# Pacing of the row-gather DMAs on the GpSimd queue, and the share of edge groups served from the typed tables

A Trainium2 kernel in raw Bass, reviewed for correctness before it was run.

## The reference

~~~python
import numpy as np
import jax
import jax.numpy as jnp
def _softmax(x, axis=-1):
    return jax.nn.softmax(x, axis=axis)
def _gelu(x):
    return jax.nn.gelu(x, approximate=True)
def _silu(x):
    return jax.nn.silu(x)
def _sigmoid(x):
    return jax.nn.sigmoid(x)
def _layernorm(x, axis=-1, eps=1e-05):
    m = jnp.mean(x, axis=axis, keepdims=True)
    v = jnp.var(x, axis=axis, keepdims=True)
    return (x - m) / jnp.sqrt(v + eps)
def _scatter_add(tgt, idx, src, axis=0):
    return tgt.at[idx].add(src)
def _segment_sum(src, seg, n):
    return jax.ops.segment_sum(src, seg, n)
kernel_name = 'mk_gnn_preln_d4_gnn_r16_87b0ba'
def setup_inputs(seed: int=0):
    np.random.seed(seed)
    _w = jnp.asarray
    def _rec_inputs():
        import jax
        import jax.numpy as jnp
        _gk = jax.random.key(seed)
        x = 0.0001712 + 1 * jax.random.normal(jax.random.fold_in(_gk, 1), (6250, 16), jnp.float32)
        _s = jax.random.randint(jax.random.fold_in(_gk, 2), (100000,), 0, 6250, jnp.int32)
        _d = jax.random.randint(jax.random.fold_in(_gk, 3), (100000,), 0, 6250, jnp.int32)
        _loop = jnp.arange(6250, dtype=jnp.int32)
        src = jnp.concatenate([_s, _d, _loop])
        dst = jnp.concatenate([_d, _s, _loop])
        _o = jnp.argsort(dst, stable=True)
        src = src[_o]
        dst = dst[_o]
        edge_attr_16 = -0.00010739 + 0.99994 * jax.random.normal(jax.random.fold_in(_gk, 12), (206250, 16), jnp.float32)
        edge_type_8 = jax.random.randint(jax.random.fold_in(_gk, 14), (206250,), 0, 8, jnp.int32)
        edge_type_90 = jax.random.randint(jax.random.fold_in(_gk, 15), (206250,), 0, 90, jnp.int32)
        return (x, src, dst, edge_attr_16, edge_type_8, edge_type_90)
    x, src, dst, edge_attr_16, edge_type_8, edge_type_90 = _rec_inputs()
    def _L0_gnn_setup():
        import jax, jax.numpy as jnp
        import numpy as np
        N = 3125
        E = 25000
        IN_CH = 16
        SLOPE = 0.01
        def leaky(v):
            return jnp.where(v > 0, v, SLOPE * v)
        def gcn_conv(x, src, dst, W, b, n):
            h = x @ W
            deg = jnp.zeros((n,), x.dtype).at[dst].add(1.0) + 1.0
            dinv = jax.lax.rsqrt(deg)
            norm = dinv[src] * dinv[dst]
            agg = jax.ops.segment_sum(h[src] * norm[:, None], dst, num_segments=n)
            agg = agg + h * (dinv * dinv)[:, None]
            return agg + b
        key = jax.random.key(seed)
        ks = jax.random.split(key, 24)
        def w(k, i, o):
            return jax.random.normal(k, (i, o), jnp.float32) / np.sqrt(i)
        inp = {'x': jax.random.normal(ks[0], (N, IN_CH), jnp.float32), 'edge_index': jax.random.randint(ks[1], (2, E), 0, N, jnp.int64), 'enc_W0': w(ks[2], IN_CH, 64), 'enc_b0': jnp.zeros((64,), jnp.float32), 'enc_W1': w(ks[3], 64, 128), 'enc_b1': jnp.zeros((128,), jnp.float32), 'enc_W2': w(ks[4], 128, 64), 'enc_b2': jnp.zeros((64,), jnp.float32), 'lat_W0': w(ks[5], 64, 32), 'lat_b0': jnp.zeros((32,), jnp.float32), 'lat_W1': w(ks[6], 32, 3), 'lat_b1': jnp.zeros((3,), jnp.float32), 'dfc_W0': w(ks[7], 3, 32), 'dfc_b0': jnp.zeros((32,), jnp.float32), 'dfc_W1': w(ks[8], 32, 64), 'dfc_b1': jnp.zeros((64,), jnp.float32), 'dec_W0': w(ks[9], 64, 128), 'dec_b0': jnp.zeros((128,), jnp.float32), 'dec_W1': w(ks[10], 128, 64), 'dec_b1': jnp.zeros((64,), jnp.float32), 'dec_W2': w(ks[11], 64, IN_CH), 'dec_b2': jnp.zeros((IN_CH,), jnp.float32)}
        return inp
    _L0_gnn_all = _L0_gnn_setup()
    _L0_gnn_in = {k: v for k, v in _L0_gnn_all.items() if k in ('enc_W0', 'enc_b0', 'enc_W1', 'enc_b1', 'enc_W2', 'enc_b2', 'lat_W0', 'lat_b0', 'lat_W1', 'lat_b1', 'dfc_W0', 'dfc_b0', 'dfc_W1', 'dfc_b1', 'dec_W0', 'dec_b0', 'dec_W1', 'dec_b1', 'dec_W2', 'dec_b2')}
    del _L0_gnn_all
    def _L1_gnn_setup():
        import jax, jax.numpy as jnp
        import numpy as np
        N_NODES = 6250
        N_EDGES = 62500
        MSG_DIM = 16
        HID_DIM = 16
        N_EDGE_TYPE = 8
        key = jax.random.key(seed)
        ks = jax.random.split(key, 9)
        features = jax.random.normal(ks[0], (N_NODES, HID_DIM), dtype=jnp.float32)
        edge_src = jax.random.randint(ks[1], (N_EDGES,), 0, N_NODES, dtype=jnp.int32)
        edge_dst = jax.random.randint(ks[2], (N_EDGES,), 0, N_NODES, dtype=jnp.int32)
        edge_type = jax.random.randint(ks[3], (N_EDGES,), 0, N_EDGE_TYPE, dtype=jnp.int32)
        edge_emb = jax.random.normal(ks[4], (N_EDGE_TYPE, MSG_DIM * HID_DIM), dtype=jnp.float32) * 0.1
        s = 1.0 / np.sqrt(HID_DIM)
        w_ih = jax.random.uniform(ks[5], (3 * HID_DIM, MSG_DIM), minval=-s, maxval=s, dtype=jnp.float32)
        w_hh = jax.random.uniform(ks[6], (3 * HID_DIM, HID_DIM), minval=-s, maxval=s, dtype=jnp.float32)
        b_ih = jax.random.uniform(ks[7], (3 * HID_DIM,), minval=-s, maxval=s, dtype=jnp.float32)
        b_hh = jax.random.uniform(ks[8], (3 * HID_DIM,), minval=-s, maxval=s, dtype=jnp.float32)
        return {'features': features, 'edge_src': edge_src, 'edge_dst': edge_dst, 'edge_type': edge_type, 'edge_emb': edge_emb, 'w_ih': w_ih, 'w_hh': w_hh, 'b_ih': b_ih, 'b_hh': b_hh}
    _L1_gnn_all = _L1_gnn_setup()
    _L1_gnn_in = {k: v for k, v in _L1_gnn_all.items() if k in ('edge_emb', 'w_ih', 'w_hh', 'b_ih', 'b_hh')}
    del _L1_gnn_all
    def _L2_gnn_setup():
        import jax, jax.numpy as jnp
        import numpy as np
        N_NODES = 62500
        key = jax.random.key(seed)
        k1, k2, k3 = jax.random.split(key, 3)
        x = jax.random.normal(k1, (N_NODES, 16), dtype=jnp.float32)
        edge_index = jax.random.randint(k2, (2, 250000), 0, N_NODES, dtype=jnp.int64)
        W = jax.random.normal(k3, (16, 16), dtype=jnp.float32) * (1.0 / np.sqrt(16.0))
        b = jnp.zeros((16,), dtype=jnp.float32)
        return {'x': x, 'edge_index': edge_index, 'W': W, 'b': b}
    _L2_gnn_all = _L2_gnn_setup()
    _L2_gnn_in = {k: v for k, v in _L2_gnn_all.items() if k in ('W', 'b')}
    del _L2_gnn_all
    def _L3_gnn_setup():
        import jax, jax.numpy as jnp
        import numpy as np
        N, E, IN, OUT, R, B = (3125, 50000, 16, 16, 90, 30)
        key = jax.random.key(seed)
        ks = jax.random.split(key, 9)
        h = jax.random.normal(ks[0], (N, IN), dtype=jnp.float32)
        he = jax.random.normal(ks[1], (E, IN), dtype=jnp.float32)
        Ws = jax.random.normal(ks[2], (OUT, IN), dtype=jnp.float32) * 0.1
        Wa = jax.random.normal(ks[3], (1, 3 * OUT), dtype=jnp.float32) * 0.1
        weight = jax.random.normal(ks[4], (B, IN, OUT), dtype=jnp.float32) * 0.1
        w_comp = jax.random.normal(ks[5], (R, B), dtype=jnp.float32) * 0.1
        src = jax.random.randint(ks[6], (E,), 0, N)
        dst = jax.random.randint(ks[7], (E,), 0, N)
        rel_type = jax.random.randint(ks[8], (E,), 0, R)
        return {'h': h, 'he': he, 'Ws': Ws, 'Wa': Wa, 'weight': weight, 'w_comp': w_comp, 'src': src, 'dst': dst, 'rel_type': rel_type}
    _L3_gnn_all = _L3_gnn_setup()
    _L3_gnn_in = {k: v for k, v in _L3_gnn_all.items() if k in ('Ws', 'Wa', 'weight', 'w_comp')}
    del _L3_gnn_all
    return {'x': x, 'src': src, 'dst': dst, 'edge_attr_16': edge_attr_16, 'edge_type_8': edge_type_8, 'edge_type_90': edge_type_90, 'L0_gnn_enc_W0': _L0_gnn_in['enc_W0'], 'L0_gnn_enc_b0': _L0_gnn_in['enc_b0'], 'L0_gnn_enc_W1': _L0_gnn_in['enc_W1'], 'L0_gnn_enc_b1': _L0_gnn_in['enc_b1'], 'L0_gnn_enc_W2': _L0_gnn_in['enc_W2'], 'L0_gnn_enc_b2': _L0_gnn_in['enc_b2'], 'L0_gnn_lat_W0': _L0_gnn_in['lat_W0'], 'L0_gnn_lat_b0': _L0_gnn_in['lat_b0'], 'L0_gnn_lat_W1': _L0_gnn_in['lat_W1'], 'L0_gnn_lat_b1': _L0_gnn_in['lat_b1'], 'L0_gnn_dfc_W0': _L0_gnn_in['dfc_W0'], 'L0_gnn_dfc_b0': _L0_gnn_in['dfc_b0'], 'L0_gnn_dfc_W1': _L0_gnn_in['dfc_W1'], 'L0_gnn_dfc_b1': _L0_gnn_in['dfc_b1'], 'L0_gnn_dec_W0': _L0_gnn_in['dec_W0'], 'L0_gnn_dec_b0': _L0_gnn_in['dec_b0'], 'L0_gnn_dec_W1': _L0_gnn_in['dec_W1'], 'L0_gnn_dec_b1': _L0_gnn_in['dec_b1'], 'L0_gnn_dec_W2': _L0_gnn_in['dec_W2'], 'L0_gnn_dec_b2': _L0_gnn_in['dec_b2'], 'L1_gnn_edge_emb': _L1_gnn_in['edge_emb'], 'L1_gnn_w_ih': _L1_gnn_in['w_ih'], 'L1_gnn_w_hh': _L1_gnn_in['w_hh'], 'L1_gnn_b_ih': _L1_gnn_in['b_ih'], 'L1_gnn_b_hh': _L1_gnn_in['b_hh'], 'L2_gnn_W': _L2_gnn_in['W'], 'L2_gnn_b': _L2_gnn_in['b'], 'L3_gnn_Ws': _L3_gnn_in['Ws'], 'L3_gnn_Wa': _L3_gnn_in['Wa'], 'L3_gnn_weight': _L3_gnn_in['weight'], 'L3_gnn_w_comp': _L3_gnn_in['w_comp']}
def reference(x, src, dst, edge_attr_16, edge_type_8, edge_type_90, L0_gnn_enc_W0, L0_gnn_enc_b0, L0_gnn_enc_W1, L0_gnn_enc_b1, L0_gnn_enc_W2, L0_gnn_enc_b2, L0_gnn_lat_W0, L0_gnn_lat_b0, L0_gnn_lat_W1, L0_gnn_lat_b1, L0_gnn_dfc_W0, L0_gnn_dfc_b0, L0_gnn_dfc_W1, L0_gnn_dfc_b1, L0_gnn_dec_W0, L0_gnn_dec_b0, L0_gnn_dec_W1, L0_gnn_dec_b1, L0_gnn_dec_W2, L0_gnn_dec_b2, L1_gnn_edge_emb, L1_gnn_w_ih, L1_gnn_w_hh, L1_gnn_b_ih, L1_gnn_b_hh, L2_gnn_W, L2_gnn_b, L3_gnn_Ws, L3_gnn_Wa, L3_gnn_weight, L3_gnn_w_comp):
    import jax
    import jax.numpy as jnp
    def _L0_gnn_ref(x, edge_index, enc_W0, enc_b0, enc_W1, enc_b1, enc_W2, enc_b2, lat_W0, lat_b0, lat_W1, lat_b1, dfc_W0, dfc_b0, dfc_W1, dfc_b1, dec_W0, dec_b0, dec_W1, dec_b1, dec_W2, dec_b2):
        import jax, jax.numpy as jnp
        import numpy as np
        N = 3125
        E = 25000
        IN_CH = 16
        SLOPE = 0.01
        def leaky(v):
            return jnp.where(v > 0, v, SLOPE * v)
        def gcn_conv(x, src, dst, W, b, n):
            h = x @ W
            deg = jnp.zeros((n,), x.dtype).at[dst].add(1.0) + 1.0
            dinv = jax.lax.rsqrt(deg)
            norm = dinv[src] * dinv[dst]
            agg = jax.ops.segment_sum(h[src] * norm[:, None], dst, num_segments=n)
            agg = agg + h * (dinv * dinv)[:, None]
            return agg + b
        src, dst = (edge_index[0], edge_index[1])
        n = x.shape[0]
        h = leaky(gcn_conv(x, src, dst, enc_W0, enc_b0, n))
        h = leaky(gcn_conv(h, src, dst, enc_W1, enc_b1, n))
        h = leaky(gcn_conv(h, src, dst, enc_W2, enc_b2, n))
        h = leaky(h @ lat_W0 + lat_b0)
        h = h @ lat_W1 + lat_b1
        h = leaky(h @ dfc_W0 + dfc_b0)
        h = leaky(h @ dfc_W1 + dfc_b1)
        h = leaky(gcn_conv(h, src, dst, dec_W0, dec_b0, n))
        h = leaky(gcn_conv(h, src, dst, dec_W1, dec_b1, n))
        h = leaky(gcn_conv(h, src, dst, dec_W2, dec_b2, n))
        return jnp.tanh(h)
    def _L1_gnn_ref(features, edge_src, edge_dst, edge_type, edge_emb, w_ih, w_hh, b_ih, b_hh):
        import jax, jax.numpy as jnp
        import numpy as np
        N_NODES = 6250
        N_EDGES = 62500
        MSG_DIM = 16
        HID_DIM = 16
        N_EDGE_TYPE = 8
        n_nodes = features.shape[0]
        A = edge_emb[edge_type].reshape(-1, MSG_DIM, HID_DIM)
        h_src = features[edge_src]
        msg = jnp.einsum('emh,eh->em', A, h_src)
        m = jax.ops.segment_sum(msg, edge_dst, num_segments=n_nodes)
        gi = m @ w_ih.T + b_ih
        gh = features @ w_hh.T + b_hh
        i_r, i_z, i_n = jnp.split(gi, 3, axis=-1)
        h_r, h_z, h_n = jnp.split(gh, 3, axis=-1)
        r = jax.nn.sigmoid(i_r + h_r)
        z = jax.nn.sigmoid(i_z + h_z)
        n = jnp.tanh(i_n + r * h_n)
        h_new = (1.0 - z) * n + z * features
        return h_new
    def _L2_gnn_ref(x, edge_index, W, b):
        import jax, jax.numpy as jnp
        import numpy as np
        N_NODES = 62500
        n = x.shape[0]
        row, col = (edge_index[0], edge_index[1])
        h = x @ W
        deg = jax.ops.segment_sum(jnp.ones_like(col, dtype=h.dtype), col, num_segments=n) + 1.0
        dinv = jax.lax.rsqrt(deg)
        norm = dinv[row] * dinv[col]
        msgs = h[row] * norm[:, None]
        agg = jax.ops.segment_sum(msgs, col, num_segments=n)
        out = agg + h * (dinv * dinv)[:, None] + b
        return out
    def _L3_gnn_ref(h, he, Ws, Wa, weight, w_comp, src, dst, rel_type):
        import jax, jax.numpy as jnp
        import numpy as np
        N, E, IN, OUT, R, B = (3125, 50000, 16, 16, 90, 30)
        n_nodes, in_dim = h.shape
        num_bases, _, out_dim = weight.shape
        num_rels = w_comp.shape[0]
        V = weight.reshape(in_dim, num_bases, out_dim)
        W_rel = jnp.matmul(w_comp, V).reshape(num_rels, in_dim, out_dim)
        h_src = h[src]
        z_src = h_src @ Ws.T
        z_dst = h[dst] @ Ws.T
        z_e = he @ Ws.T
        e = jnp.concatenate([z_src, z_e, z_dst], axis=1) @ Wa.T
        msg = jnp.einsum('ei,eio->eo', h_src, W_rel[rel_type]) * e
        h_out = jax.ops.segment_sum(msg, dst, num_segments=n_nodes)
        return h_out
    edge_index = jnp.stack([src, dst])
    h = jnp.maximum(_layernorm(x, axis=-1), 0.0)
    x = x + _L0_gnn_ref(h, edge_index, L0_gnn_enc_W0, L0_gnn_enc_b0, L0_gnn_enc_W1, L0_gnn_enc_b1, L0_gnn_enc_W2, L0_gnn_enc_b2, L0_gnn_lat_W0, L0_gnn_lat_b0, L0_gnn_lat_W1, L0_gnn_lat_b1, L0_gnn_dfc_W0, L0_gnn_dfc_b0, L0_gnn_dfc_W1, L0_gnn_dfc_b1, L0_gnn_dec_W0, L0_gnn_dec_b0, L0_gnn_dec_W1, L0_gnn_dec_b1, L0_gnn_dec_W2, L0_gnn_dec_b2)
    h = jnp.maximum(_layernorm(x, axis=-1), 0.0)
    x = x + _L1_gnn_ref(h, src, dst, edge_type_8, L1_gnn_edge_emb, L1_gnn_w_ih, L1_gnn_w_hh, L1_gnn_b_ih, L1_gnn_b_hh)
    h = jnp.maximum(_layernorm(x, axis=-1), 0.0)
    x = x + _L2_gnn_ref(h, edge_index, L2_gnn_W, L2_gnn_b)
    h = jnp.maximum(_layernorm(x, axis=-1), 0.0)
    x = x + _L3_gnn_ref(h, edge_attr_16, L3_gnn_Ws, L3_gnn_Wa, L3_gnn_weight, L3_gnn_w_comp, src, dst, edge_type_90)
    return x
_drawn_inputs = setup_inputs
def setup_inputs(seed=0):
    import zlib
    import numpy as np
    out = dict(_drawn_inputs(seed))
    spreads = {'L0_gnn_enc_b0': (0.0, 0.8),
     'L0_gnn_enc_b1': (0.0, 0.8),
     'L0_gnn_enc_b2': (0.0, 2.0),
     'L0_gnn_lat_b0': (0.0, 2.0),
     'L0_gnn_lat_b1': (0.0, 1.204),
     'L0_gnn_dfc_b0': (0.0, 1.157),
     'L0_gnn_dfc_b1': (0.0, 1.253),
     'L0_gnn_dec_b0': (0.0, 0.8),
     'L0_gnn_dec_b1': (0.0, 0.282),
     'L0_gnn_dec_b2': (0.0, 0.8),
     'L2_gnn_b': (0.0, 0.1)}
    factors = {'L0_gnn_enc_W0': 3.242,
     'L0_gnn_enc_W1': 5.829,
     'L0_gnn_lat_W0': 3.206,
     'L1_gnn_b_hh': 2.74}
    for name, (base, spread) in spreads.items():
        noise = np.random.default_rng([zlib.crc32(name.encode()), seed]).standard_normal(out[name].shape)
        drawn = base * np.exp(spread * noise) if base else spread * noise
        out[name] = jnp.asarray(drawn.astype(out[name].dtype))
    for name, factor in factors.items():
        out[name] = (out[name] * factor).astype(out[name].dtype)
    return out
~~~

## The kernel before

This version passed the check below.

Parts that the change does not touch are left out, as marked.

~~~python
import concourse.bass as bass
from concourse import mybir
from contextlib import ExitStack
F32, BF16, F16, I32, U32 = mybir.dt.float32, mybir.dt.bfloat16, mybir.dt.float16, mybir.dt.int32, mybir.dt.uint32
FP8, U8 = mybir.dt.float8e4, mybir.dt.uint8
ALU = mybir.AluOpType
ACT = mybir.ActivationFunctionType
AX = mybir.AxisListType
P = 128
N, E, F = 6250, 206250, 16
NT = -(-N // P)
NP = NT * P
SUP = 8
BODY = 2 * SUP
ITS = -(-E // (P * BODY))
ET = ITS * BODY
EP = ET * P
SG = ET // SUP
SE = SUP * P
MROWS = NP + 2 * 64
R8, R90 = 8, 90
CH = 448
NCH = NP // CH
RING = 4
TG = 7
EPS = 1e-5
SLOPE = 0.01
WIN = 64
GD = 16
NG = NP // GD
GC = CH // GD
WINDOWS = ((0, 6), (2, 11), (5, 15), (8, 16), (12, 16))
KT = len(WINDOWS)
SLOTS = KT * P
SUB = 32
NSUB = -(-EP // (SUB * P))
COLS = NT * GD
CW = NT * max(b - a for a, b in WINDOWS)
HD = GD // 2
BG = 4
QG = 2
QT = QG * KT
NB = NG // BG
BC = GC // BG
UNIT = 16.0
TOP = 14
REL_TOP = 12
LAST_AT = 96
TINY, HUGE = 2.0 ** -100, 2.0 ** 100
H_TOP = 4.0
NEVER = -1.0e6
KK = 8
STACKS = -(-NT // KK)
GROUPS = NT // TG
HALVES = 2
HE = SE // HALVES
GJ = -(-NP // (KK * P))
LASTK = NP // KK - (GJ - 1) * P
ROWS6 = LASTK + KK
QR = P // 4
HSCALE = 2.0 ** 11
FAR = -32768.0
RC = F + 1
XW = 7 * F
FU = F + 2
XC = R90 * RC
LEAD1, DIRECT1, ROWS_AHEAD = 3, 80, 12
PLAIN, LEAD, DIRECT = 11, 2, 90
SPLIT_FROM = 4
FIRST_TILES = 12
BEYOND = 1 << 20
STEP = 8.0
HIT = 2.0 ** -6
NEAR = 1 / 8.25 ** 2
class Counted:
    def __init__(self, nc, name):
        self.sem = nc.alloc_semaphore(name)
        self.n = 0
    def by(self, ins, k=1):
        ins.then_inc(self.sem, k)
        self.n += k
        return (self.sem, self.n)
class Looped:
    def __init__(self, nc, name, per=1, step=1):
        self.sem, self.per, self.step, self.n0 = nc.alloc_semaphore(name), per, step, 0
    def credit(self, eng, depth):
        eng.sem_inc(self.sem, depth * self.step)
        self.n0 += depth * self.step
    def credit_dma(self, ins):
        ins.then_inc(self.sem, self.step)
        self.n0 += self.step
    def at(self, it, k):
        return it * (self.per * self.step) + (self.n0 + k * self.step)
    def close(self, its):
        self.n0 += its * self.per * self.step
        return (self.sem, self.n0)
def need(eng, *tokens):
    for sem, value in tokens:
        eng.wait_ge(sem, value)
def program(nc, t, wcols, out):
    pe, dve, act, pool, sp = nc.tensor, nc.vector, nc.scalar, nc.gpsimd, nc.sync
    engines = [pe.engine, dve.engine, act.engine, pool.engine, sp.engine]
    life = ExitStack()
    turns = nc.alloc_semaphore("turns")
    def hold(eng, sem, value):
        eng.wait_ge(sem, value)
        eng.sem_inc(turns, 1)
    done = {e: Counted(nc, f"done_{n}") for e, n in ((pe, "pe"), (dve, "dve"), (act, "act"), (pool, "pool"))}
    s_load = Counted(nc, "loaded")
    def step(eng, ins):
        return done[eng].by(ins)
    def link(eng, ins):
        tok = step(eng, ins)
        need(eng, tok)
        return tok
    def sb(stack, name, shape, dt=F32):
        return stack.enter_context(nc.sbuf_tensor(name, list(shape), dt))
    def banks(stack, name, n):
        return [stack.enter_context(nc.psum_tensor(f"{name}{b}", [P, 512], F32)) for b in range(n)]
    adj = nc.dram_tensor("adj", (NCH, P, NT * CH), FP8).ap()
    rec_dram = nc.dram_tensor("edge_records", (EP + SLOTS, 2), F32).ap()
    h_dram = nc.dram_tensor("h_rows", (NP, F), F32).ap()
    keys_dram = nc.dram_tensor("src_div8_mod8_rows", (2, EP), F16).ap()
    key2_dram, key1_dram = keys_dram[0:1, :], keys_dram[1:2, :]
    last_dram = nc.dram_tensor("last_keys", (2 * SG, 4, HE), F16).ap()
    i1_dram = nc.dram_tensor("typed_rows_8", (P, ET), I32).ap()
    t1_dram = nc.dram_tensor("typed_table_8", (NP * R8, F), F32).ap()
    i3_dram = nc.dram_tensor("typed_rows_90", (P, ET), I32).ap()
    t3_dram = nc.dram_tensor("typed_table_90", (NP * R90, RC), F32).ap()
    type3_dram = nc.dram_tensor("type_90_row", (1, EP), F16).ap()
    term_dram = nc.dram_tensor("edge_terms", (P, ET), F32).ap()
    u_dram = nc.dram_tensor("u_row", (1, 3 * F), F32).ap()
    m1_dram = nc.dram_tensor("m1_rows", (MROWS, 2, 2 * F), F32).ap()
    m3_dram = nc.dram_tensor("m3_rows", (MROWS, 2, 2 * F), F32).ap()
    v_dram = {c: nc.dram_tensor(f"v_rows{c}", (NP, c), F32).ap() for c in (F, 64)}
    s_dram = {c: nc.dram_tensor(f"s_rows{c}", (MROWS, c), F32).ap() for c in (F, 64)}
    rel_dram = nc.dram_tensor("rel_flat", (F, R90, F), F32).ap()
    X = sb(life, "X", [P, NT, F])
    W = sb(life, "W", [P, t["wpack"].shape[1]])
    I128 = sb(life, "I128", [P, P])
    dloc = sb(life, "dloc", [P, ET])
    baseI = sb(life, "baseI", [P, SG], I32)
    dinvN = sb(life, "dinvN", [P, NT])
    iotaP = sb(life, "iotaP", [P, 1])
    iotaPi = sb(life, "iotaPi", [P, 1], I32)
    iota128 = sb(life, "iota128", [P, P])
    H = sb(life, "H", [P, NT, F])
    q1 = sb(life, "q1", [P, NT, F])
    mean = sb(life, "mean", [P, NT])
    var = sb(life, "var", [P, NT])
    rel = sb(life, "rel", [R90, 3, 256], BF16)
    t_u = sb(life, "t_u", [P, 3 * F])
    path = sb(life, "path", [P, 1], I32)
    onerow = sb(life, "onerow", [1, P])
    bad = sb(life, "bad", [P, 4])
    allones = sb(life, "allones", [P, P])
    build_or_wx = sb(life, "build_or_wx", [P, NG + CW // 2 + P + 1])
    goff = build_or_wx[0:1, 0:NG].bitcast(I32)
    iotaC = build_or_wx[:, NG:NG + CW // 2].bitcast(F16)
    spread = build_or_wx[:, NG + CW // 2:NG + CW // 2 + P]
    ones16 = sb(life, "ones16", [P, 32], F16)
    diag = sb(life, "diag", [P, P // 2], FP8)
    latent_w = sb(life, "latent_w", [32, 32])[:, :]
    latent_b = sb(life, "latent_b", [32, 1])[:, :]
    growth = sb(life, "growth", [1, 10])
    pause = sb(life, "pause", [P, 1])
    rel_scale = sb(life, "rel_scale", [R90, 4])
    hit_value = sb(life, "hit_value", [P, 1])
    rel2 = rel[:, :, :].bitcast(F16)[:, 0:2, :]
    def w(name):
        if not isinstance(name, str):
            return name
        r, c0, c1 = wcols[name]
        return W[0:r, c0:c1]
    def over(ap, n):
        return ap.rearrange("p (a o) -> p a o", o=1).to_broadcast([ap.shape[0], ap.shape[1], n])
    def powers(v, top):
        link(dve, dve.tensor_scalar(v[:, 0:1], v[:, 0:1], TINY, HUGE, ALU.max, ALU.min))
        link(dve, dve.tensor_scalar(v[:, 1:2].bitcast(I32), v[:, 0:1].bitcast(I32), 0x7F800000, None, ALU.bitwise_and))
        link(dve, dve.tensor_scalar(v[:, 2:3].bitcast(I32), v[:, 1:2].bitcast(I32), -1.0, float((254 + top) << 23), ALU.mult, ALU.add))
        return link(dve, dve.tensor_scalar(v[:, 3:4], v[:, 1:2], 2.0 ** -top, None, ALU.mult))
    def under(ap, n):
        return ap.rearrange("p (o a) -> p o a", o=1).to_broadcast([ap.shape[0], n, ap.shape[1]])
    def spread_of(tiles):
        h, q = H[:, tiles, :], q1[:, tiles, :]
        link(dve, dve.tensor_reduce(mean[:, tiles], X[:, tiles, :], AX.X, ALU.add))
        link(dve, dve.scalar_tensor_tensor(h, over(mean[:, tiles], F), -1.0 / F, X[:, tiles, :], ALU.mult, ALU.add))
        link(dve, dve.tensor_tensor(q, h, h, ALU.mult))
        return link(dve, dve.tensor_reduce(var[:, tiles], q, AX.X, ALU.add))
    def norm_of_spread(tok):
        need(dve, tok)
        need(act, link(dve, dve.tensor_scalar(var[:, :], var[:, :], 1.0 / F, EPS, ALU.mult, ALU.add)))
        need(dve, step(act, act.activation(var[:, :], var[:, :], ACT.Sqrt)))
        link(dve, dve.reciprocal(var[:, :], var[:, :]))
        return link(dve, dve.scalar_tensor_tensor(H[:, :, :], H[:, :, :], 0.0, over(var[:, :], F), ALU.max, ALU.mult))
    def norm(x_tok):
        need(dve, x_tok)
        link(dve, dve.tensor_reduce(mean[:, :], X[:, :, :], AX.X, ALU.add))
        link(dve, dve.tensor_scalar(mean[:, :], mean[:, :], 1.0 / F, None, ALU.mult))
        link(dve, dve.tensor_tensor(H[:, :, :], X[:, :, :], over(mean[:, :], F), ALU.subtract))
        link(dve, dve.tensor_tensor(q1[:, :, :], H[:, :, :], H[:, :, :], ALU.mult))
        link(dve, dve.tensor_reduce(var[:, :], q1[:, :, :], AX.X, ALU.add))
        need(act, link(dve, dve.tensor_scalar(var[:, :], var[:, :], 1.0 / F, EPS, ALU.mult, ALU.add)))
        need(dve, step(act, act.activation(var[:, :], var[:, :], ACT.Sqrt)))
        link(dve, dve.reciprocal(var[:, :], var[:, :]))
        return link(dve, dve.scalar_tensor_tensor(H[:, :, :], H[:, :, :], 0.0, over(var[:, :], F), ALU.max, ALU.mult))
    ring = [sb(life, f"ring{r}", [P, NT, CH], FP8) for r in range(RING)]
    dinvB = sb(life, "dinvB", [P, NP])
    build = ExitStack()
    RB, OB, CB = 4, 4, 3
    recs_in = [sb(build, f"recs{i}", [P, BG, KT, 2]) for i in range(RB)]
    lo16 = [sb(build, f"lo16_{i}", [P, BG * KT], F16) for i in range(2)]
    iotaQ = sb(build, "iotaQ", [P, P, QT], F16)
    C0, C4 = (NT * (WINDOWS[j][1] - WINDOWS[j][0]) for j in (0, KT - 1))
    colsF = sb(build, "colsF", [P, C0])
    firstof = sb(build, "firstof", [P, BG, KT])
    offset = [sb(build, f"offset{i}", [P, BG, KT]) for i in range(2)]
    keys4 = [sb(build, f"keys4_{i}", [P, C4], FP8) for i in range(OB)]
    keys0 = [sb(build, f"keys0_{i}", [P, C0], FP8) for i in range(OB // 2)]
    lows = [sb(build, f"lows{i}", [P, P, QT], F16) for i in range(3)]
    keys = [sb(build, f"keys{i}", [P, KT - 1, CW], F16) for i in range(OB)]
    part_deg = sb(build, "part_deg", [P, 2 * CH])
    zf = sb(build, "zf", [P, ET])
    deg_sum = sb(build, "deg_sum", [P, 1])
    third = sb(build, "third", [P, 2 * CH // P])
# ... lines 226 to 237 left out
    cells = [build.enter_context(nc.psum_tensor(f"cells{i}", [P, 2, 512], F32)) for i in range(CB)]
    degs = build.enter_context(nc.psum_tensor("degs", [P, 512], F32))
    degN = degs[:, CH:CH + NT]
    spreadN = build.enter_context(nc.psum_tensor("spreadN", [P, 512], F32))
    s_in_rec = [nc.alloc_semaphore(f"rec_in{i}") for i in range(RB)]
    s_hot = nc.alloc_semaphore("onehots_made")
    s_act_hot = nc.alloc_semaphore("act_onehots_made")
    s_offset = nc.alloc_semaphore("offsets_made")
    s_lo = nc.alloc_semaphore("lows_cast")
    s_cell = nc.alloc_semaphore("cells_counted")
    s_evict = nc.alloc_semaphore("cells_kept")
    s_diag = nc.alloc_semaphore("diagonal_added")
    s_kept = [nc.alloc_semaphore(f"chunk_stored{r}") for r in range(RING)]
    s_part = nc.alloc_semaphore("degree_parts")
    s_partc = nc.alloc_semaphore("degree_parts_copied")
    s_deg = nc.alloc_semaphore("degrees_summed")
    s_root = nc.alloc_semaphore("degree_roots")
    s_dinv = nc.alloc_semaphore("dinv_made")
    s_wide = nc.alloc_semaphore("dinv_spread")
    s_widec = nc.alloc_semaphore("dinv_spread_kept")
    s_ask, s_limit, s_limitc = (nc.alloc_semaphore(f"limits_{x}") for x in ("asked", "multiplied", "copied"))
    s_checked = nc.alloc_semaphore("edges_checked")
    s_var, s_varc = nc.alloc_semaphore("variances"), nc.alloc_semaphore("variance_roots")
# ... lines 261 to 319 left out
    FIRST_BELOW = 24
# ... lines 321 to 375 left out
    LIMITS, CHECK, SORTED = (16, 28, 40), 4, 80
    size = lambda name, rows: absW[0:rows, wcols[name][1] - c0:wcols[name][2] - c0]
    bias = lambda name: absB[0:wcols[name][0], wcols[name][1] - b0:wcols[name][1] - b0 + 1]
    ENDS = (("enc2", P, 3, 64), ("dfc1", 32, 6, 64), ("dec1", P, 4, 64), ("dec2", 64, 2, F))
# ... lines 380 to 456 left out
    DEG_MM, DEG_COPY, DEG_SUM, DEG_ROOT, DEG_INV, DEG_WIDE = 15, 17, 19, 20, 25, (26, 32)
    ROOT = ACT.Abs_reciprocal_sqrt
    PT = 2 * CH // P
    WIDE = ((0, 4), (4, PT))
# ... lines 461 to 480 left out
    def make_onehots():
        for g in range(NG):
# ... lines 483 to 498 left out
            for j, (a, b) in enumerate(WINDOWS[:KT - 1]):
                if j == 0 and g % 3 == 2:
                    continue
                C = (b - a) * NT
# ... lines 503 to 524 left out
    FIRST, LAST = ([f(j for j, (a, b) in enumerate(WINDOWS) if a < (h + 1) * HD and b > h * HD) for h in range(2)] for f in (min, max))
# ... lines 526 to 594 left out
    AHEAD = 2
# ... lines 596 to 729 left out
    def gru_step(tag, sums, c, h_turned, reload):
        gru = ExitStack()
        C = sums.shape[1]
        pair = sb(gru, tag + "gru_pair", [P, NT, C])
        M = sb(gru, tag + "gru_m", [P, NT, F])
        MT = sb(gru, tag + "gru_MT", [P, STACKS, P])
        gates = sb(gru, tag + "gru_gates", [P, NT, 2 * F])
        new = pair[:, :, 2 * F:3 * F] if C == 4 * F else sb(gru, tag + "gru_new", [P, NT, F])[:, :, :]
        made = gru.enter_context(nc.psum_tensor(tag + "gru_made", [P, STACKS, 512], F32))
# ... lines 739 to 780 left out
    def finish(tag, l3, sums, counts):
        C = sums.shape[1]
        both = sb(l3, f"{tag}M", [P, NT, C])
        M = [both[:, :, i * 2 * F:(i + 1) * 2 * F] for i in range(C // (2 * F))]
# ... lines 785 to 802 left out
    def general_degrees():
# ... lines 804 to 811 left out
        hist = s.enter_context(nc.psum_tensor("gen_hist", [P, 512], F32))
# ... lines 813 to 840 left out
    def layers_general(h_tok):
        tag = "g_"
        def dense_scope(name):
            s = ExitStack()
            return dict(
                Y=sb(s, f"{name}_Y", [P, NP]),
# ... lines 847 to 1011 left out
        def table_from_Y(d, name, Fi, Fo, toks, layer=None, leaky=False):
            ps = d["ps"]
            ready = [] if layer else list(toks)
            PER = 2
# ... lines 1016 to 1106 left out
    def layers_fast(h_tok):
# ... lines 1108 to 1110 left out
        s_lasts = Counted(nc, "last_keys_stored")
        rows_in = [Counted(nc, f"rows_in{b}") for b in range(ROWS_AHEAD)]
        sums_out = [Counted(nc, f"sums_out{h}") for h in range(2)]
        c_hot, c_dst = (Counted(nc, f"dve_{x}") for x in ("hot", "dst"))
        c_t, c_gat, c_fold, c_a = (Counted(nc, f"pe_{x}") for x in ("table", "gathered", "folded", "summed"))
        c_tab, c_sel, c_G, c_sums = (Counted(nc, f"act_{x}") for x in ("table", "selected", "rows", "sums"))
        s_used = nc.alloc_semaphore("chunk_used")
        s_chunk = [nc.alloc_semaphore(f"chunk_in{r}") for r in range(RING + 2)]
# ... lines 1119 to 1136 left out
        def dense_scope(name, tables=2, Fo=64):
            s = ExitStack()
            ps = banks(s, f"{name}_ps", 8)
            return dict(
                T=[sb(s, f"{name}_T{i}", [P, NT, 2 * Fo], F16) for i in range(tables)],
# ... lines 1142 to 1147 left out
                Y=[sb(s, f"{name}_Y{i}", [P, 2 * CH]) for i in range(4)],
# ... lines 1149 to 1349 left out
        def edge_terms(s):
            BT = 8
# ... lines 1352 to 1483 left out
        def typed_layer(x_spread, HT):
            s = ExitStack()
            kinds = ["table" if k >= LEAD1 and (k - LEAD1 + 1) * DIRECT1 // (SG - LEAD1) > (k - LEAD1) * DIRECT1 // (SG - LEAD1) else "matmul" for k in range(SG)]
            PK = [k for k in range(SG) if kinds[k] == "matmul"]
            GK = [k for k in range(SG) if kinds[k] == "table"]
            n = len(PK)
            after = [[g for g, k in enumerate(GK) if PK[i] < k and (i + 1 == n or k < PK[i + 1])] for i in range(n)]
            RG = 8
# ... lines 1492 to 1506 left out
            G = [sb(s, f"G{b}", [P, SUP, 2, F], F16) for b in range(2)]
# ... lines 1508 to 1515 left out
            Y = HT[:, :, :].rearrange("p b c -> p (b c)")
# ... lines 1517 to 1529 left out
            for x in whole:
                blank = step(pool, pool.memset(x[:, F:2 * F], 0.0))
            act.wait_ge(*blank)
            assert len(stage) == -(-NT // 4)
            iota_ready = step(pool, pool.iota(iota8[:, :], pattern=[[1, R8]], base=0, channel_multiplier=0))
            def turn_rows(h_tok):
                pe.wait_ge(*h_tok)
                for b in range(STACKS):
                    m = min(KK, NT - b * KK)
                    ins = pe.transpose(ps_g[b // 4][0:m * F, b % 4 * P:(b % 4 + 1) * P], H[:, b * KK:b * KK + m, :].rearrange("p t f -> p (t f)"), I128[:, :])
                    if b == 3:
                        dve.wait_ge(*c_t.by(ins))
                        first = c_tabd.by(dve.tensor_copy(Y[:, 0:4 * P], ps_g[0][:, :]))
                tok = c_t.by(ins)
                act.wait_ge(*tok)
                act.activation(Y[:, 4 * P:(STACKS - 1) * P], ps_g[1][:, 0:(STACKS - 5) * P], ACT.Copy)
                return first, c_tab.by(act.activation(Y[0:m * F, (STACKS - 1) * P:STACKS * P], ps_g[1][0:m * F, (STACKS - 5) * P:(STACKS - 4) * P], ACT.Copy))
            def make_table(turned):
                four = [ps_f, ps_t, ps_m, ps_a]
                kept = []
                pe.wait_ge(*turned[0])
                pe.wait_ge(*blocks_ready)
                for i, b in enumerate(range(0, NT, 4)):
                    m = min(4, NT - b)
                    if i >= 4:
                        pe.wait_ge(*kept[i - 4])
                    if b == 4 * KK:
                        pe.wait_ge(*turned[1])
                    k0 = b % KK * F
                    tok = c_t.by(pe.matmul(four[i % 4][:, 0:m * P], Y[k0:k0 + m * F, b // KK * P:(b // KK + 1) * P],
                                           blocks[k0:k0 + m * F, b % KK * P:(b % KK + m) * P], start=True, stop=True, tile_position=(k0, 0)))
                    to, fro = stage[i][:, 0:m, :], four[i % 4][:, 0:m * P].rearrange("p (t c) -> p t c", c=P)
                    if i % 2:
                        act.wait_ge(*tok)
                        kept.append(c_tab.by(act.activation(to, fro, ACT.Copy)))
                    else:
                        dve.wait_ge(*tok)
                        kept.append(c_tabd.by(dve.tensor_copy(to, fro)))
                    sp.wait_ge(*kept[-1])
                    s_tab.by(sp.dma_start(t1_dram[b * P * R8:(b + m) * P * R8, :].rearrange("(t p k) o -> p t (k o)", p=P, k=R8), to), 16)
                return kept, tok
            def load_keys(i):
                b = i % 3
                if i >= 3:
                    sp.wait_ge(*hot_tok[i - 3])
                e = slice(PK[i] * SE, (PK[i] + 1) * SE)
                k_in[b].by(sp.dma_start(krow[b][:, :], key2_dram[:, e].to_broadcast([P, SE])), 16)
                rows8 = last_dram[2 * PK[i]:2 * PK[i] + 2].rearrange("h r e -> (h r) e").rearrange("r (q e) -> r q e", q=1)
                keys_tok[i] = k_in[b].by(sp.dma_start(klast[b][:, :], rows8.to_broadcast([8, LASTK, HE])), 16)
            def fetch_rows(g):
                b, k = g % RG, GK[g]
                if g == 0:
                    pool.wait_ge(*index_ready)
                    pool.wait_ge(s_tab.sem, s_tab.n)
                if g >= RG:
                    pool.wait_ge(*a_tok[g - RG])
                for j in range(SUP):
                    r_tok_[g] = r_in[b].by(pool.indirect_dma_start(
                        rows[b][:, j, :], None, t1_dram, bass.IndirectOffsetOnAxis(ap=idxA[:, k * SUP + j:k * SUP + j + 1], axis=0)), 16)
                    link(pool, pool.memset(pause[:, :], 0.0))
            def make_hot(i):
                b = i % 2
                dve.wait_ge(*keys_tok[i])
                if i >= 2:
                    dve.wait_ge(*gat[i - 2, HALVES - 1])
                for j in range(GJ - 1):
                    dve.tensor_scalar(hot[b][:, j, :], krow[i % 3][:, :], w("at_key")[:, j:j + 1], None, ALU.is_equal)
                hot_tok[i] = c_hot.by(dve.tensor_scalar(hot[b][:, GJ - 1, 0:HE], klast[i % 3][:, :], w("at_key")[:, GJ - 1:GJ], None, ALU.is_equal))
            def gather(i):
                b = i % 2
                pe.wait_ge(*hot_tok[i])
                if i:
                    pe.wait_ge(*selt[i - 1, HALVES - 1])
                for g in range(2 * HALVES):
                    at = slice(QR * g, QR * g + ROWS6)
                    pe.matmul(ps_g[g][:, 0:HE], last[at, :], hot[b][at, GJ - 1, 0:HE], start=True, stop=False, tile_position=(QR * g, 0))
                for h in range(HALVES):
                    for p in range(2):
                        for j in range(GJ - 1):
                            ins = pe.matmul(ps_g[2 * h + p][:, 0:HE], parts[p][:, j, :], hot[b][:, j, h * HE:(h + 1) * HE], start=False, stop=j == GJ - 2)
                    gat[i, h] = c_gat.by(ins)
                    if i and h == 0:
                        fold_tok[i - 1] = gat[i, h]
                        keep_rows(i - 1)
                    act.wait_ge(*gat[i, h])
                    for p in range(2):
                        selt[i, h] = c_sel.by(act.activation(sel[b][2 * h + p][:, :], ps_g[2 * h + p][:, 0:HE], ACT.Relu))
            def fold_rows(i):
                pe.wait_ge(*selt[i, HALVES - 1])
                if i:
                    pe.wait_ge(*G_tok[i - 1])
                for j in range(SUP):
                    h, q = j // (SUP // HALVES), j % (SUP // HALVES)
                    for p in range(2):
                        c = (2 * j + p) * F
                        ins = pe.matmul(ps_f[:, c:c + F], sel[i % 2][2 * h + p][:, q * P:(q + 1) * P], fold[:, :], start=True, stop=True)
                if i + 1 == n:
                    fold_tok[i] = c_fold.by(ins)
            def keep_rows(i):
                act.wait_ge(*fold_tok[i])
                if i >= 2:
                    act.wait_ge(*typed_tok[i - 2])
                G_tok[i] = c_G.by(act.activation(G[i % 2][:, :, :, :], ps_f[:, 0:2 * P].rearrange("p (e z f) -> p e z f", z=2, f=F), ACT.Copy))
            def make_typed(i):
                b, k = i % 2, PK[i]
                if i >= 2:
                    dve.wait_ge(*typed_tok[i - 2])
                    dve.wait_ge(*byt_tok[i - 2])
                dve.tensor_tensor(dsth[b][:, :, :], under(iota128[:, 0:WIN], SUP), over(dloc[:, k * SUP:(k + 1) * SUP], WIN), ALU.is_equal)
                dve.wait_ge(*c_typed.by(dve.tensor_tensor(tyh[b][:, :, :], under(iota8[:, :], SUP), over(t8A[:, k * SUP:(k + 1) * SUP], R8), ALU.is_equal)))
                dve.wait_ge(*G_tok[i])
                for p in range(2):
                    gp = G[b][:, :, p, :].rearrange("p e (o f) -> p e o f", o=1).to_broadcast([P, SUP, R8, F])
                    ty = tyh[b][:, :, :].rearrange("p e (r o) -> p e r o", o=1).to_broadcast([P, SUP, R8, F])
                    typed_tok[i] = c_typed.by(dve.tensor_tensor(typed[b][:, p, :, :, :], gp, ty, ALU.mult))
            def sum_types(i):
                b = i % 2
                if i == n:
                    sum_rows_behind(n - 1)
# ... lines 1649 to 1808 left out
        def relation_layer(x_spread, terms, wx, w_ready):
            s = ExitStack()
            flat = [ring[r][:, :, :].rearrange("p k d -> p (k d)") for r in range(RING)]
            HOT = (GJ - 1) * SE
# ... lines 1813 to 1820 left out
            ST = len(stage)
            wide = flat[3].bitcast(F32)[:, 3 * XC:3 * XC + GJ * KK * F].rearrange("p (j c) -> p j c", j=GJ)
            HxT = dinvB[:, :].bitcast(BF16)[0:XW, 0:NP]
            termA = dinvB[:, NP // 2:NP // 2 + ET]
            kinds = ["plain" if k < PLAIN else "matmul" if k < PLAIN + LEAD else
                     "table" if (k - PLAIN - LEAD + 1) * DIRECT // (SG - PLAIN - LEAD) > (k - PLAIN - LEAD) * DIRECT // (SG - PLAIN - LEAD)
                     else "matmul" for k in range(SG)]
            EK = [k for k in range(SG) if kinds[k] != "table"]
            GK = [k for k in range(SG) if kinds[k] == "table"]
# ... lines 1830 to 1832 left out
            RG, RT, MC = 6, 12, 2 * F + 1
            I16 = sb(s, "l3_I16", [P, P], BF16)
            idxA = sb(s, "l3_idxA", [P, ET], U32)
            srcA = sb(s, "l3_srcA", [P, PLAIN * SUP], U32)
            krow = [sb(s, f"l3_krow{b}", [P, SE], F16) for b in range(2)]
            trow = [sb(s, f"l3_trow{b}", [P, SE], F16) for b in range(2)]
            tyh = [sb(s, f"l3_tyh{b}", [P, SE], BF16) for b in range(3)]
            sel = [[sb(s, f"l3_sel{b}_{h}", [P, HE], F16) for h in range(2 * HALVES)] for b in range(2)]
            G = [sb(s, f"l3_G{b}", [P, SUP, FU]) for b in range(2)]
# ... lines 1842 to 1860 left out
            r_tok_, dst_tok, slot_free, tab_tok, dstg_tok, rows_tok, rt_tok, stored_tok = ({} for _ in range(8))
            s_all.by(act.dma_start(srcA[:, :], t["src_pm"][:, 0:PLAIN * SUP].bitcast(U32)), 16)
            src_ready = (s_all.sem, s_all.n)
            need(act, *terms)
# ... lines 1865 to 1883 left out
                    bank = bank3[i % 3][:, :].bitcast(BF16)
                    if i >= 3:
                        pe.wait_ge(*kept[i - 3])
                    for m in range(TG):
                        ins = pe.transpose(bank[0:XW, m * P:(m + 1) * P], Hx[:, b + m, :], I16[:, :])
                    act.wait_ge(*c_xt.by(ins))
                    kept.append(c_xkept.by(act.activation(HxT[:, b * P:(b + TG) * P], bank[0:XW, 0:TG * P], ACT.Copy)))
                pe.wait_ge(*kept[-1])
                pe.wait_ge(*w_ready)
            def table_tile(m):
                bank3 = [ps_g[0], ps_g[1], ps_f]
                for j in range(3):
                    c = slice(j * XC // 3, (j + 1) * XC // 3)
                    if m:
                        pe.wait_ge(*tab_tok[m - 1, j])
                    tok = c_t.by(pe.matmul(bank3[j][:, 0:XC // 3], HxT[:, m * P:(m + 1) * P], wx[:, c], start=True, stop=True))
                    if m < FIRST_TILES and j == 1:
                        dve.wait_ge(*tok)
                        if m >= ST:
                            dve.wait_ge(*stored_tok[m - ST])
                        tab_tok[m, j] = c_x.by(dve.tensor_copy(stage[m % ST][:, c], bank3[j][:, 0:XC // 3]))
                    else:
                        act.wait_ge(*tok)
                        if m >= ST and j == 0:
                            act.wait_ge(*stored_tok[m - ST])
                        tab_tok[m, j] = c_tab.by(act.activation(stage[m % ST][:, c], bank3[j][:, 0:XC // 3], ACT.Copy))
                for j in range(1, 3):
                    sp.wait_ge(*tab_tok[m, j])
                stored_tok[m] = s_tab[m % ST].by(sp.dma_start(t3_dram[m * P * R90:(m + 1) * P * R90, :].rearrange("(p r) c -> p (r c)", p=P), stage[m % ST]), 16)
            def load_edges(i):
                b, k = i % 2, EK[i]
                if i >= 2:
                    sp.wait_ge(*ty_tok[i - 2])
                e = slice(k * SE, (k + 1) * SE)
                keys_tok[i] = k_in[b].by(sp.dma_start(trow[b][0:R90, :], type3_dram[:, e].to_broadcast([R90, SE])), 16)
                if by_matmul[i]:
                    k_in[b].by(sp.dma_start(krow[b][:, :], key2_dram[:, e].to_broadcast([P, SE])), 16)
                    k_in[b].by(sp.dma_start(trow[b][LAST_AT:LAST_AT + LASTK, :], key2_dram[:, e].to_broadcast([LASTK, SE])), 16)
                    keys_tok[i] = k_in[b].by(sp.dma_start(trow[b][LAST_AT + LASTK:LAST_AT + ROWS6, :], key1_dram[:, e].to_broadcast([KK, SE])), 16)
            def fetch_plain_rows(r):
                b = r % RG
                if r >= RG:
                    pool.wait_ge(*slot_free[r - RG])
                for j in range(SUP):
                    r_tok_[r] = r_in[RT - RG + b].by(pool.indirect_dma_start(
                        rows[b][:, j, 0:F], None, h_dram, bass.IndirectOffsetOnAxis(ap=srcA[:, r * SUP + j:r * SUP + j + 1], axis=0)), 16)
            def fetch_table_rows(g):
                b, k = g % RT, GK[g]
                if g == 0:
                    pool.wait_ge(*index_ready)
                    for m in range(NT - ST, NT):
                        pool.wait_ge(*stored_tok[m])
                if g >= RT:
                    pool.wait_ge(*a_tok[GK[g - RT]])
                elif g >= RT - RG:
                    pool.wait_ge(*slot_free[max(r for r in range(PLAIN) if r % RG == g - (RT - RG))])
                for j in range(SUP):
                    rt_tok[g] = r_in[b].by(pool.indirect_dma_start(
                        table_rows[b][:, j, 0:RC], None, t3_dram, bass.IndirectOffsetOnAxis(ap=idxA[:, k * SUP + j:k * SUP + j + 1], axis=0)), 16)
                    link(pool, pool.memset(pause[:, :], 0.0))
            def make_hot(i):
                b = i % 2
                dve.wait_ge(*keys_tok[i])
                if by_matmul[i]:
                    if i >= 2 and by_matmul[i - 2]:
                        dve.wait_ge(*gat[i - 2, HALVES - 1])
                    else:
                        for m in range(NT - ST, NT):
                            if m % ST >= 3:
                                dve.wait_ge(*stored_tok[m])
                    for j in range(GJ - 1):
                        dve.tensor_scalar(hot[b][:, j, :], krow[b][:, :], w("at_key")[:, j:j + 1], None, ALU.is_equal)
                if i >= 3:
                    dve.wait_ge(*w_tok[i - 3, SUP // 2 - 1])
                ty_tok[i] = c_ty.by(dve.tensor_scalar(tyh[i % 3][:, :], trow[b][:, :], w("at_type_or_last"), hit_value[:, :], ALU.is_equal, ALU.mult))
            def make_dst(tile, k, tok):
                if tok:
                    dve.wait_ge(*tok)
                return c_dst.by(dve.tensor_tensor(tile, under(iota128[:, 0:WIN], SUP), over(dloc[:, k * SUP:(k + 1) * SUP], WIN), ALU.is_equal))
            def gather(i, h, p):
                b = i % 2
                if h == 0 and p == 0:
                    pe.wait_ge(*ty_tok[i])
                if (p, "sel") in selt:
                    pe.wait_ge(*selt[p, "sel"])
                for j in range(GJ - 1):
                    pe.matmul(ps_g[p][:, 0:HE], parts[p][:, j, :], hot[b][:, j, h * HE:(h + 1) * HE], start=j == 0, stop=False)
                ins = pe.matmul(ps_g[p][:, 0:HE], parts[p][:, GJ - 1, :], tyh[i % 3][:, h * HE:(h + 1) * HE], start=False, stop=True)
                gat[i, h] = c_gat.by(ins)
                act.wait_ge(*gat[i, h])
                if h == 0 and p == 0 and i >= 2 and by_matmul[i - 2]:
                    act.wait_ge(*fold_tok[i - 2])
                selt[p, "sel"] = selt[i, h] = c_sel.by(act.activation(sel[b][2 * h + p][:, :], ps_g[p][:, 0:HE], ACT.Relu))
            def fold_rows(i):
                pe.wait_ge(*selt[i, HALVES - 1])
                if i and by_matmul[i - 1]:
                    pe.wait_ge(*G_tok[i - 1])
                for j in range(SUP):
                    h, q = j // (SUP // HALVES), j % (SUP // HALVES)
                    for p in range(2):
                        ins = pe.matmul(ps_f[:, j * FU:(j + 1) * FU], sel[i % 2][2 * h + p][:, q * P:(q + 1) * P], fold[:, :], start=p == 0, stop=p == 1)
                fold_tok[i] = c_fold.by(ins)
            def keep_rows(i):
                act.wait_ge(*fold_tok[i])
                if i >= 2:
                    act.wait_ge(*prod_tok[i - 2, SUP // 2 - 1])
                    act.wait_ge(*e_tok[i - 2])
                G_tok[i] = c_G.by(act.activation(G[i % 2][:, :, :], ps_f[:, 0:SUP * FU].rearrange("p (e c) -> p e c", c=FU), ACT.Copy, scale=1.0 / HSCALE))
            def expand(i, half):
                if half == 0:
                    pe.wait_ge(*ty_tok[i])
                for q in range(half * SUP // 4, (half + 1) * SUP // 4):
                    if i:
                        pe.wait_ge(*prod_tok[i - 1, q])
                    for j in (2 * q, 2 * q + 1):
                        for p in range(2):
                            ins = pe.matmul(ps_w[q][:, (j % 2) * 256:(j % 2 + 1) * 256], tyh[i % 3][0:R90, j * P:(j + 1) * P], rel2[:, p, :], start=p == 0, stop=p == 1)
                    if q % 2:
                        w_tok[i, q - 1] = w_tok[i, q] = c_w.by(ins)
# ... lines 2003 to 2059 left out
            def put_sums(k):
# ... lines 2061 to 2066 left out
                C = F if kinds[k] != "table" else RC
# ... lines 2068 to 2071 left out
            TILES = [0] + [FIRST_TILES + 4 * i for i in range(PLAIN - 1)] + [NT]
# ... lines 2073 to 2083 left out
            for i in range(n + 2):
                tiles = range(min(NT, TILES[i]), min(NT, TILES[i + 1])) if i < PLAIN else ()
                if i + 1 < n:
                    load_edges(i + 1)
                if i < n:
                    for g in after[i]:
                        fetch_table_rows(g)
                ahead = 1 if 1 <= i < PLAIN else len(tiles)
                for m in tiles[:ahead]:
                    table_tile(m)
                if i == PLAIN:
                    need(pe, *part_toks)
                    pe.wait_ge(*tab_tok[NT - 1, 2])
# ... lines 2097 to 2121 left out
                for m in tiles[ahead + 1:]:
                    table_tile(m)
                if i + 1 < PLAIN:
                    pool.wait_ge(*tab_tok[max(tiles), 2])
                    fetch_plain_rows(i + 1)
# ... lines 2127 to 2169 left out
    for sem in unused_by_general:
        nc.release_semaphore(sem)
# ... lines 2172 to 2176 left out
def layout(inputs):
# ... lines 2178 to 2218 left out
    d["gru_rows"] = np.stack([np.tile(np.concatenate([bi, zero]), KK), np.tile(np.concatenate([bh[0:2 * F], zero, bh[2 * F:]]), KK)])
    ws = {
# ... lines 2221 to 2224 left out
        "gcn": np.concatenate([a["L2_gnn_W"]] * 2), "gcn_b_row": np.tile(a["L2_gnn_b"], 512 // F)[None], "dec_b2_row": np.tile(g("dec_b2"), 512 // F)[None], "emb": a["L1_gnn_edge_emb"],
# ... lines 2226 to 2228 left out
    A = a["L1_gnn_edge_emb"].reshape(R8, F, F)
# ... lines 2230 to 2237 left out
    ws["enc0_row"] = np.tile(g("enc_b0"), TG)[None]
    ws["dfc1_w"] = g("dfc_W1")
    ws["dfc1_row"] = np.tile(g("dfc_b1"), TG)[None]
# ... lines 2241 to 2254 left out
def kernel(**inputs):
# ... lines 2256 to 2259 left out
    t = {k: nc.dram_tensor(f"in_{k}", v.shape, mybir.dt.from_np(v.dtype), kind="ExternalInput").ap() for k, v in arrays.items()}
    out = nc.dram_tensor("out_x", (P, NT * F), F32, kind="ExternalOutput").ap()
# ... lines 2262 to 2265 left out
~~~

## The change

Each indirect DMA that fetches typed-table rows was followed by a small GpSimd memset whose completion the queue awaited before the next DMA. The memset now has its own column of `pause` for each of the eight DMAs of a group, and waits only for the memset that wrote that column one group earlier, so the semaphore round trip leaves the issue path. With cheaper issue, more edge groups can be gathered directly: 83 instead of 80 in the typed layer and 93 instead of 90 in the relation layer. The matmul path loses those groups.

~~~diff
--- before.py
+++ after.py
@@ -63,10 +63,10 @@
 RC = F + 1
 XW = 7 * F
 FU = F + 2
 XC = R90 * RC
-LEAD1, DIRECT1, ROWS_AHEAD = 3, 80, 12
-PLAIN, LEAD, DIRECT = 11, 2, 90
+LEAD1, DIRECT1, ROWS_AHEAD = 3, 83, 12
+PLAIN, LEAD, DIRECT = 11, 2, 93
 SPLIT_FROM = 4
 FIRST_TILES = 12
 BEYOND = 1 << 20
 STEP = 8.0
@@ -162,9 +162,10 @@
     diag = sb(life, "diag", [P, P // 2], FP8)
     latent_w = sb(life, "latent_w", [32, 32])[:, :]
     latent_b = sb(life, "latent_b", [32, 1])[:, :]
     growth = sb(life, "growth", [1, 10])
-    pause = sb(life, "pause", [P, 1])
+    pause = sb(life, "pause", [P, SUP])
+    paused = [[] for j in range(SUP)]
     rel_scale = sb(life, "rel_scale", [R90, 4])
     hit_value = sb(life, "hit_value", [P, 1])
     rel2 = rel[:, :, :].bitcast(F16)[:, 0:2, :]
     def w(name):
@@ -1585,9 +1586,10 @@
                     pool.wait_ge(*a_tok[g - RG])
                 for j in range(SUP):
                     r_tok_[g] = r_in[b].by(pool.indirect_dma_start(
                         rows[b][:, j, :], None, t1_dram, bass.IndirectOffsetOnAxis(ap=idxA[:, k * SUP + j:k * SUP + j + 1], axis=0)), 16)
-                    link(pool, pool.memset(pause[:, :], 0.0))
+                    need(pool, *paused[j])
+                    paused[j] = [step(pool, pool.memset(pause[:, j:j + 1], 0.0))]
             def make_hot(i):
                 b = i % 2
                 dve.wait_ge(*keys_tok[i])
                 if i >= 2:
@@ -1939,9 +1941,10 @@
                     pool.wait_ge(*slot_free[max(r for r in range(PLAIN) if r % RG == g - (RT - RG))])
                 for j in range(SUP):
                     rt_tok[g] = r_in[b].by(pool.indirect_dma_start(
                         table_rows[b][:, j, 0:RC], None, t3_dram, bass.IndirectOffsetOnAxis(ap=idxA[:, k * SUP + j:k * SUP + j + 1], axis=0)), 16)
-                    link(pool, pool.memset(pause[:, :], 0.0))
+                    need(pool, *paused[j])
+                    paused[j] = [step(pool, pool.memset(pause[:, j:j + 1], 0.0))]
             def make_hot(i):
                 b = i % 2
                 dve.wait_ge(*keys_tok[i])
                 if by_matmul[i]:
~~~

## The check

The check is the build for the chip, then a run in the instruction-level simulator with its race detector on. The run must end, and the outputs must be finite and agree with the reference within bounds. The ways it can end:

A. it passes
B. a data race: two accesses to the same memory (SBUF, PSUM or DRAM) that nothing orders, a PSUM bank conflict among them
C. a semaphore race: a wait that different increments can meet, or an increment or clear that is not ordered with a wait and can change what the wait sees
D. deadlock or hang: instructions wait on each other for ever, whether the build finds the cycle, the simulator stops, or the run times out
E. NaN or inf turns up in an output or on the way
F. wrong values: finite, but they differ from the reference by more than the check allows
G. a read of memory that was never written or still holds another tile's data, or an access out of bounds
H. the build refuses the kernel: no space, an operand or instruction that the hardware rules do not allow, or a check of the builder such as low-precision accumulation
I. the chip stops the program with an error

## The review, before the run

**Pause columns.** GpSimd alone writes `pause` in the code shown, and nothing reads it.
- Two writes of one column are ordered by `need(pool, *paused[j])`, which waits for the token from `step(pool, pool.memset(pause[:, j:j + 1], 0.0))`.
- The eight columns are disjoint 4-byte words, so neighbouring memsets need no order.
- The list lives in `program`, so the relation layer's first trip waits for the typed layer's last memsets. On the very first trip the lists are empty and `need` emits nothing.
- Item assignment from the nested functions needs no `nonlocal`.

**Semaphore.** The wait is on `done[pool]`, with, inside one layer, up to seven later increments already issued.
- Only GpSimd raises that counter, one per instruction, in queue order, so the value identifies the older memset.
- DVE uses the same form: `typed_tok[i - 2]` is awaited after the increments of trip i-1 were issued.
- The typed and relation gathers add 1408 increments instead of 1360. Each wait names an earlier instruction, so no cycle arises.

**Ordering lost with `link`.** The old wait also made the queue observe all of GpSimd's earlier compute.
- The gathers do not rely on it. `fetch_rows` waits for `index_ready`, `s_tab` and `a_tok[g - RG]`. `fetch_table_rows` waits for `index_ready`, `stored_tok`, `slot_free` and `a_tok[GK[g - RT]]`.
- From the second group on, `paused[j]` covers GpSimd's own compute before the previous group's memset, though not the data of the gathers issued there.
- Only pause memsets stay unobserved at a layer's end, and that buffer lives for the whole program.
- `fetch_plain_rows` already issues eight indirect DMAs with no pause, so back-to-back issue is established.

**DMA counts and buffers.** Each group adds 8 × 16 to its slot's semaphore, and the final token asks for all of it. Slot reuse is still gated by consumption, so at most 8 typed groups or 12 relation groups are in flight, as before.

**Group split.** ET is 1616, so SG is 202.
- Typed: 83 of the 199 groups after LEAD1, leaving n = 119 (was 122).
- Relation: 93 of 189 after PLAIN and LEAD, leaving n = 109 (was 112).
- Both ratios are below one half, so no two table groups are adjacent and each `after[i]` holds at most one.
- The first table groups remain k = 5 and k = 15. The startup tests on `by_matmul[i - 2]` and on the shared `hot`/`stage` storage see the same sequence.
- The last table groups remain 197, 199 and 201. The 598 padded edges all fall in group 201, which already used the table.
- Both n change from even to odd. The visible double buffers take their order from token dictionaries indexed by i, and the special case `i + 1 == n` is expressed through n.
- The denser split does not plausibly outrun `a_tok`: eight typed slots span about eleven matmul steps, and twelve relation slots span about twelve.

**Indices and initialisation.** `idxA` is allocated for all ET columns in the relation layer, and `typed_rows_8` and `typed_rows_90` are (P, ET). The tables cover NP × 8 and NP × 90 rows. A newly direct group needs no new index or table row.

**Numerics.** Three more groups per layer take values from the fp32 tables that already serve 80 and 90 groups. That should not move the error noticeably.

**Space.** `pause` grows from 4 to 32 bytes per partition. `ring` (87,808 bytes) and `dinvB` (25,088) dominate the permanent allocation. The layer scopes are only partly visible, so a build filled to the last few bytes cannot be excluded. PSUM is unchanged.

The place that deserves the least trust is the loosened GpSimd wait: a race detector stricter about same-engine completion on GpSimd than on DVE would object there. An omitted whole-tile write to `pause` in the fast path between the two layers would also race.

A 0.84, B 0.05, C 0.03, D 0.01, E 0.005, F 0.015, G 0.01, H 0.035, I 0.005.

Forecast: A.

## The result

The version passed the check. It also gave the right result on a Trainium2 chip.

## An earlier try

An earlier version of this change failed with a data race:

~~~text
RaceCondition: Single-core race (core 0)
WRITE(pause) without proper synchronization with prior op WRITE(pause) which is Pool instruction #345, but this WRITE is only synchronized with Pool instructions through #337.
Prior Instruction I-20781 :  PL Memset out=[dt.float32@pause_set:[[1, 128], [1, 1]]] mode=Const constant=0 
Current Instruction I-20785 :  PL Memset out=[dt.float32@pause_set:[[1, 128], [1, 1]]] mode=Const constant=0 
~~~

From that version to this one:

~~~diff
--- before.py
+++ after.py
@@ -157,19 +157,20 @@
     build_or_wx = sb(life, "build_or_wx", [P, NG + CW // 2 + P + 1])
     goff = build_or_wx[0:1, 0:NG].bitcast(I32)
     iotaC = build_or_wx[:, NG:NG + CW // 2].bitcast(F16)
     spread = build_or_wx[:, NG + CW // 2:NG + CW // 2 + P]
     ones16 = sb(life, "ones16", [P, 32], F16)
     diag = sb(life, "diag", [P, P // 2], FP8)
     latent_w = sb(life, "latent_w", [32, 32])[:, :]
     latent_b = sb(life, "latent_b", [32, 1])[:, :]
     growth = sb(life, "growth", [1, 10])
-    pause = sb(life, "pause", [P, 1])
+    pause = sb(life, "pause", [P, SUP])
+    paused = [[] for j in range(SUP)]
     rel_scale = sb(life, "rel_scale", [R90, 4])
     hit_value = sb(life, "hit_value", [P, 1])
     rel2 = rel[:, :, :].bitcast(F16)[:, 0:2, :]
     def w(name):
         if not isinstance(name, str):
             return name
         r, c0, c1 = wcols[name]
         return W[0:r, c0:c1]
     def over(ap, n):
@@ -1580,19 +1581,20 @@
                 b, k = g % RG, GK[g]
                 if g == 0:
                     pool.wait_ge(*index_ready)
                     pool.wait_ge(s_tab.sem, s_tab.n)
                 if g >= RG:
                     pool.wait_ge(*a_tok[g - RG])
                 for j in range(SUP):
                     r_tok_[g] = r_in[b].by(pool.indirect_dma_start(
                         rows[b][:, j, :], None, t1_dram, bass.IndirectOffsetOnAxis(ap=idxA[:, k * SUP + j:k * SUP + j + 1], axis=0)), 16)
-                    pool.memset(pause[:, :], 0.0)
+                    need(pool, *paused[j])
+                    paused[j] = [step(pool, pool.memset(pause[:, j:j + 1], 0.0))]
             def make_hot(i):
                 b = i % 2
                 dve.wait_ge(*keys_tok[i])
                 if i >= 2:
                     dve.wait_ge(*gat[i - 2, HALVES - 1])
                 for j in range(GJ - 1):
                     dve.tensor_scalar(hot[b][:, j, :], krow[i % 3][:, :], w("at_key")[:, j:j + 1], None, ALU.is_equal)
                 hot_tok[i] = c_hot.by(dve.tensor_scalar(hot[b][:, GJ - 1, 0:HE], klast[i % 3][:, :], w("at_key")[:, GJ - 1:GJ], None, ALU.is_equal))
             def gather(i):
@@ -1934,19 +1936,20 @@
                     for m in range(NT - ST, NT):
                         pool.wait_ge(*stored_tok[m])
                 if g >= RT:
                     pool.wait_ge(*a_tok[GK[g - RT]])
                 elif g >= RT - RG:
                     pool.wait_ge(*slot_free[max(r for r in range(PLAIN) if r % RG == g - (RT - RG))])
                 for j in range(SUP):
                     rt_tok[g] = r_in[b].by(pool.indirect_dma_start(
                         table_rows[b][:, j, 0:RC], None, t3_dram, bass.IndirectOffsetOnAxis(ap=idxA[:, k * SUP + j:k * SUP + j + 1], axis=0)), 16)
-                    pool.memset(pause[:, :], 0.0)
+                    need(pool, *paused[j])
+                    paused[j] = [step(pool, pool.memset(pause[:, j:j + 1], 0.0))]
             def make_hot(i):
                 b = i % 2
                 dve.wait_ge(*keys_tok[i])
                 if by_matmul[i]:
                     if i >= 2 and by_matmul[i - 2]:
                         dve.wait_ge(*gat[i - 2, HALVES - 1])
                     else:
                         for m in range(NT - ST, NT):
                             if m % ST >= 3:
~~~

## Which parts matter

Each of these was run through the same check:

- the change without its part at lines 67 to 68 (from `LEAD1, DIRECT1, ROWS_AHEAD = 3, 80, 12`) of the kernel before: passed the check
- the change without its part at lines 1589 to 1589 (from `link(pool, pool.memset(pause[:, :], 0.0))`) of the kernel before: passed the check
- the change without its part at lines 1943 to 1943 (from `link(pool, pool.memset(pause[:, :], 0.0))`) of the kernel before: passed the check

## Why

**What was at stake.** Each group gathered from a typed table issues eight indirect DMAs on the GpSimd queue, each followed by a memset of `pause`. Before the change, `link` made the queue wait for every memset. After the change, each memset waits for the memset that last wrote its own column, one group earlier.

**Why the columns hold.** Memset j writes `pause[:, j:j + 1]`, so the eight memsets of one group touch disjoint words. The next write of column j comes one group later, behind `need(pool, *paused[j])`. That wait names the token which `step` returned for the previous write of the column. The lists are made once in `program`, so the relation layer's first group inherits the typed layer's last tokens.

**Why the wait means what it says.** The counter `done[pool]` is raised by GpSimd's own instructions. Up to seven later memsets may be queued when the wait is reached. The Trainium skill's "TensorE: Matmul & The Clock Gate" gives each Q7 core a strict FIFO, and its "GPSIMD Engine Reference" says an instruction completes when all eight cores have finished. A later memset therefore cannot complete before the named one and fill its count. The detector raised no semaphore race.

**The slip that breaks it.** The earlier try dropped `link` and left `pool.memset(pause[:, :], 0.0)`. It failed with "WRITE(pause) without proper synchronization with prior op WRITE(pause)". The prior write was Pool instruction #345, and the current one was synchronized only through #337. Being in one queue does not order two GpSimd writes for this detector; a wait on a completion does. Two other slips should meet the same complaint, though neither was run: keeping the columns but omitting `need`, or making `paused` inside `fetch_rows` so that its tokens vanish at each call.

**The group counts.** 83 and 93 direct groups leave 119 and 109 groups that are not served from the typed tables. Both shares stay below one half (83 of 199, 93 of 189), so table groups are never adjacent. Row slots are still gated by `pool.wait_ge(*a_tok[g - RG])` and `pool.wait_ge(*a_tok[GK[g - RT]])`. Neither test depends on the memset wait that was loosened.

**What the partial runs decide.**
- With the old counts and the new pacing the check passed, so the pacing does not need the new counts.
- With `link` kept in the typed layer the check passed. The last whole-tile memset was awaited there, so the relation layer's empty lists were harmless.
- With `link` kept in the relation layer the check also passed. There the first `pool.memset(pause[:, :], 0.0)` overlaps the typed layer's last eight column writes and does not consult `paused`. Something between those writes must already order them.

**What stays open.** The line that supplies this order is not identified in the code printed above. The new counts with `link` in both places were not run. No run shows how much time is saved, or whether the memset is needed as a pause at all. The left-out code that handles the now odd n is covered only by the passing runs.

## On a chip

The version also gave the right result on a Trainium2 chip; that result shows neither the timing nor rare interleavings. The Trainium skill's "GPSIMD Engine Reference" warns that consecutive Pool instructions are no barrier between Q7 cores; in the code shown nothing reads `pause`, and every memset writes the same constant, so a misordered write there would not change a result.

## The review in hindsight

The forecast was right. The deciding step was to follow the token: the wait for column j names the previous write of that column, the list outlives both layers, and the eight columns are disjoint. The review also placed the remaining risk at the loosened GpSimd wait, which is where the earlier try failed. That try shows that the detector does demand a completion wait or an explicit drain between two GpSimd writes of the same words, and the new code supplies the wait.

One claim is too broad: "An omitted whole-tile write to `pause` in the fast path between the two layers would also race". The run with `link` kept in the relation layer makes a whole-tile write after the typed layer's column writes, and it passed. The review took the absence of an order from the printed lines alone. A whole-tile write placed directly after the typed layer was not run, so the claim may still hold for that place.

## What to carry to other kernels

When a wait after each instruction is relaxed, list the next overlapping access to the buffer, and to anything else the old wait covered, and check that a completion wait or an explicit drain still stands in between, even within GpSimd's one queue: the earlier try raced on two memsets of the same GpSimd queue. Splitting a scratch buffer into one column per instruction in flight, with a stored token per column, kept that order here while the wait lagged behind; it relies on a counter that one engine raises in queue order. Keep the tokens in a scope that lives as long as the buffer, and check any write that spans all columns separately.
